# A change to a kernel

A Trainium2 kernel in raw Bass. Each change is traced through the code before it is run; then its result is given, and at the end why.

## The inputs

From the reference program:

~~~python
kernel_name = 'mk_metaformer_d2_conv_nhwc1024_r4_0cff22'
~~~

The reference program's inputs, by name, type and shape:

~~~text
x: float32 [4, 24, 16, 256]
L0_conv_W_qkv: float32 [256, 768]
L0_conv_W_proj: float32 [256, 256]
L0_conv_b_proj: float32 [256]
L0_ffn_gate_w: float32 [256, 8]
L0_ffn_gate_b: float32 [8]
L0_ffn_w1: float32 [8, 256, 1024]
L0_ffn_b1: float32 [8, 1024]
L0_ffn_w2: float32 [8, 1024, 256]
L0_ffn_b2: float32 [8, 256]
L1_conv_W_qkv: float32 [256, 768]
L1_conv_W_proj: float32 [256, 256]
L1_conv_b_proj: float32 [256]
L1_ffn_router_w: float32 [256, 8]
L1_ffn_W1: float32 [8, 256, 1344]
L1_ffn_b1: float32 [8, 1344]
L1_ffn_W2: float32 [8, 672, 256]
L1_ffn_b2: float32 [8, 256]
~~~

## The kernel

This version passes the check below. Parts that the changes do not touch are left out, as marked.

~~~python
from contextlib import ExitStack
import concourse.bass as bass
from concourse import mybir
F32 = mybir.dt.float32
F32R = mybir.dt.float32r
BF16 = mybir.dt.bfloat16
I32 = mybir.dt.int32
ALU = mybir.AluOpType
ACT = mybir.ActivationFunctionType
AX = mybir.AxisListType
P = 128
B, N, PIX, C = 4, 24, 16, 256
BN = B * N
TOKENS = B * N * PIX
TILES = TOKENS // P
KC = C // P
HEADS, HD = 16, 16
HPH = P // HD
GROUP = 4
HGROUPS = HEADS // GROUP
NPT = P // PIX
E, TOPK = 8, 2
# ... lines 23 to 26 left out
TABLE = MAX_BLOCKS + 3
TAB = MAX_BLOCKS + MAX_BLOCKS % 2
ROW_CHUNKS = 4
BUSY_LOAD, BUSY_TOP, BUSY_LIST, BUSY_GATHER, BUSY_LAYER, BUSY_LAST, BUSY_CHUNK = 32, 28, 16, 12, 4, 4, 5
XT_BANKS = (2, 3, 7, 0, 1, 4)
EARLY_PAIRS = (1, 2)
HELD_SPLIT = 10
SLOTS = 3
V_BANKS = (6, 7, 4)
FOLD_MM, FOLD = 3, 7
PIECES = 4
# ... lines 38 to 48 stand in the diff
LN_EPS = (1e-6, 1e-5)
class LayerSems:
    def __init__(self, sem, L):
        self.conv_in = sem(f"conv_in_{L}")
        self.route_in = sem(f"route_in_{L}")
# ... lines 54 to 88 left out
        self.seeded = sem(f"seeded_{L}")
# ... lines 90 to 96 left out
        self.xT_lo = sem(f"xT_lo_{L}")
        self.h_mm = sem(f"h_mm_{L}")
        self.silu = sem(f"silu_{L}")
        self.h = sem(f"h_{L}")
        self.hT_mm = sem(f"hT_mm_{L}")
# ... lines 102 to 108 stand in the diff
        self.e_sb = sem(f"e_sb_{L}")
        self.added = sem(f"added_{L}")
        self.y_moved = sem(f"y_moved_{L}")
        self.raw_ready = sem(f"raw_ready_{L}")
        self.first_hi = sem(f"first_hi_{L}")
        self.pool_split = sem(f"pool_split_{L}")
        self.w_hi = sem(f"w_hi_{L}")
        self.w_lo = sem(f"w_lo_{L}")
        self.moe_done = sem(f"moe_done_{L}")
def metaformer(nc, x, conv_w, ffn_w, out):
    with ExitStack() as ctx:
        def sb(name, shape, dt=F32):
            return ctx.enter_context(nc.sbuf_tensor(name, shape, dt))
        def sem(name):
            return ctx.enter_context(nc.semaphore(name))
        banks = ctx.enter_context(nc.psum_tensor("banks", [P, 8, 512], F32))
        bank = [banks[:, i, :] for i in range(8)]
        w_hi = sb("w_hi", [P, SLOTS, SLOT_WORDS], F32R)
        w_lo = sb("w_lo", [P, SLOTS, SLOT_WORDS], F32R)
        raw = sb("raw", [P, 2, SLOT_WORDS])
# ... lines 129 to 136 left out
        hT_hi = sb("hT_hi", [P, 8, P], F32R)
        hT_lo = sb("hT_lo", [P, 8, P], F32R)
        xT_hi = sb("xT_hi", [P, KC, P], F32R)
        xT_lo = sb("xT_lo", [P, KC, P], F32R)
        h_sb = sb("h_sb", [P, 1024])
        blk_hot = sb("blk_hot", [P, PAIRS, TAB], BF16)
        region_a_rest = sb("region_a_rest", [P, 4096 - 2 * 1024 - 2 * C - 1024 - PAIRS * TAB // 2])
        with nc.sbuf_tensor("region_b", [P, KC * TOKENS], F32) as region_b:
            pass
        expert_io = sb("expert_io", [P, KC * TOKENS - PAIRS * P // 2])
        onehot_row = sb("onehot_row", [P, PAIRS, P], BF16)
        wqkv = sb("wqkv", [P, KC, 3 * C + E])
# ... lines 149 to 155 stand in the diff
        probs = region_a[0:BN, 0:HEADS * BN].rearrange("p (h m) -> p h m", h=HEADS)
        qmask = region_a[:, 1536:1536 + HEADS * BN].rearrange("p (h n) -> p h n", h=HEADS)
        o_sb = region_a[0:BN, :].rearrange("p (q c) -> p q c", q=PIX)
        xnT = region_b[:, :].rearrange("p (k t) -> p k t", k=KC)
        outT = region_b[:, :].rearrange("p (k n q) -> p k n q", k=KC, q=PIX)
        v_sb = raw[0:BN, 1, 0:PIX * (C + E)].rearrange("p (q c) -> p q c", q=PIX)
# ... lines 162 to 206 left out
        tab_pieces = sb("tab_pieces", [1, TABLE], I32)
# ... lines 208 to 216 left out
        silu_g = expert_io[:, 2 * C:2 * C + FFN[1].chunk * 2]
# ... lines 218 to 222 left out
        ident = sb("ident", [P, P])
# ... lines 224 to 242 left out
        lay = [LayerSems(sem, L) for L in range(2)]
        made_seq = sem("made_seq")
# ... lines 245 to 260 left out
        part_in = [sem(f"part_in{i}") for i in range(PIECES)]
        raw_dma = [sem(f"raw_dma{i}") for i in range(2)]
# ... lines 263 to 265 left out
        def wait_xn(eng, s, tiles):
            eng.wait_ge(s.xn, min(tiles, ACT_TILES))
            if tiles > ACT_TILES:
                eng.wait_ge(s.xn_dve, tiles - ACT_TILES)
        def register(b):
            return not isinstance(b, int)
        def after(b, n):
            return register(b) or b >= n
        def y_sb(b):
            return y_rows[:, bass.ds((b % 2) * C, C)] if register(b) else y_rows[:, (b % 2) * C:(b % 2 + 1) * C]
        def col(tab, b):
            return tab[:, bass.ds(b, 1)] if register(b) else tab[:, b:b + 1]
# ... lines 278 to 291 left out
        def block_loop(eng, step, lead, tab=None, gates=None):
            blocks = block_count(eng)
# ... lines 294 to 297 left out
            if tab is not None:
                eng.wait_ge(tab, 3)
            steps(eng, 2, lead, blocks, step)
            for n in range(lead, 0, -1):
                step(blocks - n, ahead=False, left=n)
            step(blocks, ahead=False, last=True)
# ... lines 304 to 312 stand in the diff
            first, end = pieces
            def piece(i):
                with eng.If(first + i < end):
                    split(first + i)
                    if i + 1 < PIECES:
                        piece(i + 1)
                with eng.Else():
                    eng.nop()
            piece(0)
# ... lines 322 to 332 stand in the diff
                v = src.rearrange("(i p) c -> p i c", p=P)
                s = lay[L]
                for done, a, b in zip(x_in, (0, 2, 4, 8), (2, 4, 8, TILES)):
                    sp.dma_start(xres[:, a:b, :], v[:, a:b, :]).then_inc(done, 16)
            def load_conv(L):
                w_qkv, w_proj, b_proj = conv_w[L]
                sp.dma_start(wqkv[:, :, 0:3 * C], w_qkv.rearrange("(k p) n -> p k n", p=P)).then_inc(lay[L].conv_in, 16)
                sp.dma_start(wproj[:, :, 0:C], w_proj.rearrange("(k p) n -> p k n", p=P)).then_inc(lay[L].conv_in, 16)
                sp.dma_start(bproj[:, :], b_proj.partition_broadcast(P)).then_inc(lay[L].conv_in, 16)
            def load_route(L):
                router, router_b = ffn_w[L][0:2]
                sp.dma_start(wroute[:, :, :], router.rearrange("(k p) n -> p k n", p=P)).then_inc(lay[L].route_in, 16)
                sp.dma_start(b_col[:, :], conv_w[L][2].rearrange("(k p) -> p k", p=P), allow_slow_non_contiguous=True).then_inc(lay[L].route_in, 16)
                if router_b is not None:
                    sp.dma_start(broute[:, :], router_b.partition_broadcast(P)).then_inc(lay[L].route_in, 16)
            def load_seed(L, e):
# ... lines 349 to 355 stand in the diff
                sp.wait_ge(seed_dma, 16 * seeds[0])
                sp.sem_inc(seed_in, 1)
            def load_expert(L, e, half):
# ... lines 359 to 369 stand in the diff
                        sp.wait_ge(lay[L].w_lo, PIECES * (e - 2) + pieces)
                        if pieces == -(-f.wide // (WORDS[L] // PIECES)):
# ... lines 372 to 388 stand in the diff
                sp.wait_ge(raw_dma[half], 16 * loads[half])
                sp.sem_inc(lay[L].raw_ready, 1)
            loads = [0, 0]
            seeds = [0]
# ... lines 393 to 395 left out
            for L in range(2):
                s = lay[L]
                for e in range(SLOTS):
# ... lines 399 to 403 left out
                for g in range(3):
                    sp.wait_ge(s.xn2, 4 * (g + 1))
                    sp.dma_start(xn_v[:, 4 * g:4 * g + 4, :], xn2[:, 4 * g:4 * g + 4, :]).then_inc(s.store, 16)
                    sp.dma_start(dst[:, 4 * g:4 * g + 4, :], xres[:, 4 * g:4 * g + 4, :]).then_inc(s.store, 16)
                sp.wait_ge(s.store, 6 * 16)
# ... lines 409 to 415 left out
                sp.wait_ge(s.gathered, 16)
                load_expert(L, SLOTS + 1, 1)
                expert_loaded(L, 1)
                if L == 0:
                    load_conv(1)
                    sp.wait_ge(s.lg, 1)
# ... lines 422 to 425 left out
                for e in range(E - 2, E):
                    sp.wait_ge(s.w_lo, PIECES * e + 1)
                    load_seed(L, e)
                    seed_loaded()
                if L == 0:
                    sp.wait_ge(s.w_lo, PIECES * E)
                    load_expert(1, 0, 0)
                    sp.wait_ge(s.tab, 2)
                    blocks = block_count(sp)
                    sp.wait_ge(s.gated, blocks)
                    sp.wait_ge(s.added, 16 * (blocks - 2))
                    sp.sem_inc(s.moe_done, 1)
                    load_x(1, mid_dram)
            sp.wait_ge(lay[1].tab, 2)
            sp.wait_ge(lay[1].added, 16 * block_count(sp))
            sp.sem_inc(lay[1].moe_done, 1)
        @block.gpsimd
        def _(pool):
            cc = [0]
            def made(ins):
                cc[0] += 1
                ins.then_inc(made_seq, 1)
                pool.wait_ge(made_seq, cc[0])
# ... lines 449 to 468 left out
            made(pool.affine_select(out=after_or_at[:, :], in_=after_or_at[:, :], compare_op=ALU.is_ge, fill=0.0,
                                    base=0, pattern=[[-1, P]], channel_multiplier=1))
            made(pool.memset(ones[:, :], 1.0))
            made(pool.iota(iota_i[:, :], pattern=[[1, P]], base=0, channel_multiplier=0))
            made(pool.tensor_copy(iota[:, :], iota_i[:, :]))
            made(pool.tensor_scalar(expert_m8[:, :], iota[:, 0:E], float(E), None, ALU.subtract))
            made(pool.iota(token_i[:, :], pattern=[[P, TILES]], base=0, channel_multiplier=0))
            made(pool.tensor_copy(tile_first[:, :], token_i[:, :]))
            made(pool.iota(token_i[:, 0:1], pattern=[[0, 1]], base=1, channel_multiplier=1))
            made(pool.tensor_copy(token_id[:, :], token_i[:, 0:1]))
            made(pool.tensor_copy(iota_bf[:, :], iota_i[:, :]))
# ... lines 480 to 487 stand in the diff
            for L in range(2):
                s = lay[L]
                w = WORDS[L] // PIECES
                for q in range(PIECES * SLOTS):
                    e, at = q // PIECES, slice((q % PIECES) * w, (q % PIECES + 1) * w)
                    pool.wait_ge(s.first_hi, q + 1)
                    if q == HELD_SPLIT:
# ... lines 495 to 500 stand in the diff
                pool.wait_ge(s.blk_hot, 1)
                blk_value(nc.gpsimd, 1, tile_first[:, :].unsqueeze(1).to_broadcast([P, TOPK, TILES])
                          ).then_inc(s.hot_blk, 1)
                pool.wait_ge(s.hot_blk, 1)
# ... lines 505 to 507 left out
                def gather(b):
                    if after(b, 2):
                        pool.wait_ge(s.xT_mm, b)
                        pool.wait_ge(s.gathered, 16 * (b - 1))
                        pool.tensor_copy(gcol[:, :], col(gather_tab, b)).then_inc(s.gcol, 1)
                        pool.wait_ge(s.gcol, b - 1)
                        pool.sem_inc(rows_go, 1)
                    rows = gcol[:, :] if after(b, 2) else gather_tab[:, b:b + 1]
                    pool.indirect_dma_start(out=xg if after(b, 1) else xg_first, out_offset=None, in_=xn_dram,
                                            in_offset=bass.IndirectOffsetOnAxis(ap=rows, axis=0)
                                            ).then_inc(s.gathered if after(b, 1) else s.gathered_first, 16)
                def scatter(b):
# ... lines 520 to 523 left out
                    pool.tensor_copy(scol[:, :], col(scatter_tab, b)).then_inc(s.scol, 1)
# ... lines 525 to 538 left out
                def last_scatter(b):
                    pool.wait_ge(s.gathered, 16 * b)
                    pool.tensor_copy(gcol[:, :], col(scatter_tab, b)).then_inc(s.scol, 1)
# ... lines 542 to 548 left out
                def step(b, ahead=True, last=False, left=0):
                    if ahead:
                        gather(b + 2)
                    if L == 0 and (last or left == 1):
                        return
                    if last:
                        last_scatter(b - 1)
                    elif after(b, 1):
                        scatter(b - 1)
                block_loop(pool, step, 2)
        @block.scalar
        def _(act):
            def high_pieces(L, p, end):
                s, f = lay[L], FFN[L]
# ... lines 563 to 569 stand in the diff
                s, f = lay[L], FFN[L]
                def first_high(p, end):
                    high_pieces(L, p, end)
                def deviations(g, second):
                    act.wait_ge(s.var, TILES * second + 4 * (g + 1))
                    nc.scalar.activation(std[:, 4 * g:4 * g + 4], mean_var[:, 4 * g:4 * g + 4, 1], ACT.Sqrt,
                                         bias=eps_col[:, second:second + 1]).then_inc(s.std, 1)
                def normalise(g):
                    act.wait_ge(s.rstd, g + 1)
                    for i in range(4 * g, 4 * g + 4):
                        nc.scalar.activation(xn[:, i, :], xres[:, i, :], ACT.Identity,
                                             bias=less_mean[:, i:i + 1], scale=rstd[:, i:i + 1]).then_inc(s.xn, 1)
# ... lines 582 to 591 left out
                def values_out(j):
                    if L == 1 and j == 0:
                        act.wait_ge(lay[0].store, 96)
                    for q in (2 * j, 2 * j + 1):
                        act.wait_ge(s.v_mm, q + 1)
                        nc.scalar.copy(v_sb[:, q, :], bank[V_BANKS[q % 3]][0:BN, 0:C + E]).then_inc(s.v, 1)
                def exponentials(g):
                    act.wait_ge(s.sub, g + 1)
                    for h in range(GROUP * g, GROUP * (g + 1)):
                        o = (h - GROUP * g) * BN
                        exps = nc.scalar.activation(probs[:, h, :], bank[g][0:BN, o:o + BN], ACT.Exp,
                                                    bias=less_max[:, h:h + 1], accum_out=row_sum[:, h:h + 1])
# ... lines 604 to 655 left out
                for g in range(3):
# ... lines 657 to 661 left out
                    for i in range(4 * g, 4 * g + 4):
                        nc.scalar.activation(xn2[:, i, :], xres[:, i, :], ACT.Identity,
                                             bias=less_mean[:, i:i + 1], scale=rstd[:, i:i + 1]).then_inc(s.xn2, 1)
                act.wait_ge(s.top2, 1)
                if L == 0:
# ... lines 667 to 673 stand in the diff
                        act.wait_ge(s.h_mm, f.chunks * b)
                    nc.scalar.copy(xT_hi[:, :, :], bank[7][:, 0:C].rearrange("p (k s) -> p k s", k=KC)
# ... lines 676 to 707 stand in the diff
                    for j in range(2):
                        if L == 0 and j == 1 and ahead:
                            e_next = expert_of(b + 1)
                            pieces = piece_range(act, b)
                        act.wait_ge(s.h_mm, f.chunks * b + j + 1)
                        if L == 0:
                            if after(b, 1):
                                act.wait_ge(s.hT_mm, 2 * b)
                            nc.scalar.activation(h_sb[:, f.chunk * j:f.chunk * (j + 1)], bank[j][:, 0:f.chunk],
                                                 ACT.Silu).then_inc(s.h, 1)
                        else:
                            if after(b, 1):
# ... lines 720 to 735 stand in the diff
                    high_pieces(1, 0, PIECES)
                    nc.scalar.activation(table_out[:, 4:5], all_ones[:, 0:1], ACT.Sqrt)
        @block.vector
        def _(dve):
# ... lines 740 to 744 left out
            for L in range(2):
                s, f = lay[L], FFN[L]
# ... lines 747 to 758 left out
                def reciprocals(g, second):
                    dve.wait_ge(s.std, 3 * second + g + 1)
                    tiles = slice(4 * g, 4 * g + 4)
                    chain(nc.vector.reciprocal(rstd[:, tiles], std[:, tiles]))
                    nc.vector.scalar_tensor_tensor(out=less_mean[:, tiles], in0=mean_var[:, tiles, 0], scalar=-1.0,
                                                   in1=rstd[:, tiles], op0=ALU.mult, op1=ALU.mult).then_inc(s.rstd, 1)
                def normalise(i, dst, done):
                    nc.vector.tensor_scalar(dst[:, i, :], xres[:, i, :], mean_var[:, i, 0:1], rstd[:, i:i + 1],
                                            ALU.subtract, ALU.mult).then_inc(done, 1)
                if L == 1:
                    dve.wait_ge(lay[0].std, 6)
                    dve.wait_ge(lay[0].xn2, TILES)
                    dve.wait_ge(lay[0].moe_done, 1)
                def x_here(j):
                    dve.wait_ge(x_in[(0, 1, 2, 2, 3, 3)[j]], 16 * (L + 1))
                    if L == 1:
                        tiles = slice(2 * j, 2 * j + 2)
# ... lines 776 to 811 left out
                for k in range(KC):
                    nc.vector.tensor_tensor(qmask[:, HPH * k:HPH * (k + 1), :],
                                            qk[:, 0, k, :].unsqueeze(1).to_broadcast([P, HPH, BN]),
                                            q_mask[:, :].unsqueeze(2).to_broadcast([P, HPH, BN]),
                                            ALU.mult).then_inc(s.qm, 1)
# ... lines 817 to 823 left out
                def sm_back(g):
                    dve.wait_ge(s.expd, g + 1)
                    chain(nc.vector.reciprocal(row_sum[:, heads(g)], row_sum[:, heads(g)]))
                    nc.vector.tensor_tensor(probs[:, heads(g), :], probs[:, heads(g), :],
                                            row_sum[:, heads(g)].unsqueeze(2).to_broadcast([BN, GROUP, BN]),
                                            ALU.mult).then_inc(s.attn, 1)
# ... lines 830 to 846 left out
                for g in range(3):
                    tiles = slice(4 * g, 4 * g + 4)
                    nc.vector.tensor_tensor(xres[:, tiles, :], xres[:, tiles, :],
                                            bproj[:, :].unsqueeze(1).to_broadcast([P, 4, C]), ALU.add).then_inc(s.b_added, 1)
# ... lines 851 to 876 left out
                def add_projected(j):
                    dve.wait_ge(s.y_mm, j + 1)
                    pair = slice(2 * (j % 4), 2 * (j % 4) + 2)
                    tiles = slice(2 * j, 2 * j + 2)
# ... lines 881 to 917 left out
                nc.vector.tensor_tensor(small[:, 0, :], m_top[:, 1, :], m_top[:, 0, :], ALU.subtract).then_inc(s.top2, 1)
# ... lines 919 to 977 left out
                chain(nc.vector.tensor_tensor(gate[:, 1, :], small[:, 0, :], gate[:, 0, :], ALU.mult))
                for v in range(2):
                    chain(nc.vector.tensor_copy(gate_part[:, v, :, :], gate[:, :, :]))
                    chain(nc.vector.tensor_tensor(gate[:, :, :], gate[:, :, :], gate_part[:, v, :, :], ALU.subtract))
# ... lines 982 to 999 stand in the diff
                    if after(b, 1):
                        dve.wait_ge(s.e_sb, b)
                    nc.vector.tensor_scalar(gated_bias[:, :], seed_row(L, e % SLOTS)[:, f.wide:f.wide + C],
                                            col(gate_tab, b), None, ALU.mult).then_inc(s.gated, 1)
# ... lines 1004 to 1007 left out
                done, due, free = blk_e[:, 1, :], blk_e[:, 2, 0:TABLE - 3], blk_e[:, 3, :]
                chain(nc.vector.tensor_scalar(free, tab_e[:, :], float(PIECES), float(PIECES * (E - SLOTS)), ALU.mult, ALU.min))
                chain(nc.vector.tensor_tensor_scan(done, ones[0:1, 0:TABLE], free, 0.0, ALU.add, ALU.min))
# ... lines 1011 to 1024 left out
                def last_onehot(b, n):
                    nc.vector.scalar_tensor_tensor(out=last_rel[:, n, :], in0=tile_first[:, :], scalar=-1.0,
                                                   in1=col(id_sb[:, 0, :], b).to_broadcast([P, TILES]),
                                                   op0=ALU.mult, op1=ALU.add).then_inc(last_hot, 1)
                    dve.wait_ge(last_hot, 2 * n + 1)
                    nc.vector.tensor_tensor(last_hots[n], iota[:, :].unsqueeze(1).to_broadcast([P, TILES, P]),
                                            last_rel[:, n, :].unsqueeze(2).to_broadcast([P, TILES, P]),
                                            ALU.is_equal).then_inc(last_hot, 1)
                def tables(b, ahead, last):
                    pieces = piece_range(dve, b) if ahead else None
                    if L == 0 and after(b, 1) and not last:
                        gate_bias(b - 1)
                    return pieces
                def step(b, ahead=True, last=False, left=0):
# ... lines 1039 to 1048 stand in the diff
                    if L == 1 and not last:
# ... lines 1050 to 1062 stand in the diff
                        dve.wait_ge(s.e_mm, b)
                        if after(b, 3):
                            dve.wait_ge(s.y_moved, b - 2)
# ... lines 1066 to 1072 stand in the diff
                            nc.vector.scalar_tensor_tensor(out=rows, in0=bank[6][:, 0:C],
                                                           scalar=col(gate_tab, b - 1), in1=gated_bias[:, :],
# ... lines 1075 to 1081 stand in the diff
        def _(pe):
            def product(out, hi, lo, w_high, w_low, first, last, onto=False):
                pe.matmul(out, hi, w_high, start=first, stop=False, skip_group_check=onto)
                pe.matmul(out, hi, w_low, start=False, stop=False, skip_group_check=onto)
                return pe.matmul(out, lo, w_high, start=False, stop=last, skip_group_check=onto)
            def keep_busy(n, bank_no):
                for _ in range(n):
                    pe.matmul(bank[bank_no][:, :], busy_in[:, :],
                              busy_in[:, :].unsqueeze(1).to_broadcast([P, 512 // P, P]), start=True, stop=True)
# ... lines 1091 to 1094 left out
            for L in range(2):
                s, f = lay[L], FFN[L]
                pe.wait_ge(s.route_in, 48 if L == 0 else 32)
                for k in range(KC):
                    mm = pe.matmul(bank[5][:, 0:E], all_ones[:, :], wroute[:, k, :], start=(k == 0), stop=(k == KC - 1))
                mm.then_inc(fold_mm, 1)
                for j in range(6):
                    wait_xn(pe, s, 2 * j + 2)
                    for i in range(2):
                        for k in range(KC):
                            mm = pe.transpose(bank[XT_BANKS[j]][:, (2 * i + k) * P:(2 * i + k + 1) * P],
                                              xn[:, 2 * j + i, k * P:(k + 1) * P], ident[:, :])
                    mm.then_inc(s.xnT_mm, 1)
                    if L == 0 and j == 1:
                        keep_busy(BUSY_CHUNK, 6)
                def values(j):
                    for q in (2 * j, 2 * j + 1):
# ... lines 1112 to 1115 left out
                        for k in range(KC):
                            of_pixel = xnT[:, k, :].rearrange("p (n q) -> p q n", q=PIX)[:, q, :]
                            mm = pe.matmul(bank[V_BANKS[q % 3]][0:BN, 0:C + E], of_pixel,
                                           wqkv[:, k, 2 * C:3 * C + E], start=(k == 0), stop=(k == KC - 1))
                        mm.then_inc(s.v_mm, 1)
                def scores(g):
# ... lines 1122 to 1124 left out
                    for h in range(GROUP * g, GROUP * (g + 1)):
                        o = (h - GROUP * g) * BN
                        mm = pe.matmul(bank[g][0:BN, o:o + BN], qmask[:, h, :], kT[:, h // HPH, :],
                                       start=False, stop=(h % GROUP == GROUP - 1))
                    mm.then_inc(s.s_mm, 1)
                def attn_transpose(g):
                    pe.wait_ge(s.attn, g + 1)
                    for h in range(GROUP * g, GROUP * (g + 1)):
                        o = (h - GROUP * g) * BN
                        mm = pe.transpose(bank[g][0:BN, o:o + BN], probs[:, h, :], ident[0:BN, 0:BN])
                    mm.then_inc(s.aT_mm, 1)
# ... lines 1136 to 1140 left out
                for v in range(2):
                    for m in range(KC):
                        for k in range(KC):
                            o = (KC * v + m) * BN
                            mm = pe.matmul(bank[5][:, o:o + BN], wqkv[:, k, v * C + m * P:v * C + (m + 1) * P],
                                           xm[:, :, k, :], start=(k == 0), stop=(k == KC - 1))
                mm.then_inc(s.qk_mm, 1)
# ... lines 1148 to 1155 left out
                for kd in range(KC):
                    for k in range(KC):
                        mm = pe.transpose(bank[5][:, (KC * kd + k) * P:(KC * kd + k + 1) * P],
                                          wproj[:, k, kd * P:(kd + 1) * P], ident[:, :])
                mm.then_inc(fold_mm, 1)
# ... lines 1161 to 1167 left out
                for k in range(KC):
                    mm = pe.matmul(bank[5][:, KC * E:KC * E + E], all_ones[:, :], b_route[:, k, :],
                                   start=(k == 0), stop=(k == KC - 1))
                mm.then_inc(fold_mm, 1)
# ... lines 1172 to 1178 left out
                for j in range(8):
# ... lines 1180 to 1182 left out
                    for h in (2 * j, 2 * j + 1):
                        o = (h - 2 * j) * C
                        mm = pe.matmul(bank[j % 4][0:BN, o:o + C], attnT[:, h, :], v_sb[:, :, h * HD:(h + 1) * HD],
                                       start=True, stop=True)
                    mm.then_inc(s.av_mm, 1)
                for j in range(8):
# ... lines 1189 to 1194 left out
                    for q in range(4):
                        mm = pe.transpose(bank[4 + j % 4][:, q * BN:(q + 1) * BN], o_sb[:, q0 + q, k * P:(k + 1) * P],
                                          ident[0:BN, 0:BN])
                    mm.then_inc(s.oT_mm, 1)
# ... lines 1199 to 1201 left out
                for j in range(6):
                    if j >= 4:
                        pe.wait_ge(s.attn, HGROUPS + j - 3)
                    for i in range(2):
                        n = NPT * (2 * j + i)
                        for k in range(KC):
                            mm = pe.matmul(bank[2 * (j % 4) + i][:, 0:C + E], outT[:, k, n:n + NPT, :], wproj[:, k, :],
                                           start=(k == 0), stop=(k == KC - 1))
                    mm.then_inc(s.y_mm, 1)
# ... lines 1211 to 1221 left out
                for j in range(PAIRS):
                    if j % (PAIRS // ROW_CHUNKS) == 0:
                        pe.wait_ge(s.hot_rows, j // (PAIRS // ROW_CHUNKS) + 2)
                    mm = pe.matmul(bank[5][:, 0:2 * TAB], onehot_row[:, j, :],
                                   onehot_blk[:, j, 0:2, :].rearrange("p v b -> p (v b)"),
                                   start=(j == 0), stop=(j == PAIRS - 1))
                mm.then_inc(s.tab_mm, 1)
                for n in range(4):
                    pe.matmul(bank[n][:, :], busy_in[:, :],
                              busy_in[:, :].unsqueeze(1).to_broadcast([P, 512 // P, P]), start=True, stop=True
# ... lines 1232 to 1234 left out
                def x_transpose(b):
                    rows = xg if after(b, 1) else xg_first
                    if after(b, 1):
                        pe.wait_ge(s.gathered, 16 * b)
                        pe.wait_ge(s.xT_lo, b)
                    else:
                        pe.wait_ge(s.gathered_first, 16)
# ... lines 1242 to 1248 stand in the diff
                def first_product(b, e):
                    pe.wait_ge(s.xT_lo, b + 1)
# ... lines 1251 to 1258 stand in the diff
                                         low[:, k, cs], False, k == KC - 1, onto=True)
                        mm.then_inc(s.h_mm, 1)
                def h_transpose(b):
                    for j in range(2):
# ... lines 1263 to 1284 stand in the diff
                        e_old = expert_of(b - 1)
                    e_new = expert_of(b + 1)
                    x_transpose(b + 1)
                    if after(b, 1):
# ... lines 1289 to 1292 left out
                e_old, e_last = expert_of(blocks - 2), expert_of(blocks - 1)
# ... lines 1294 to 1297 left out
                for j in range(PAIRS):
                    mm = pe.matmul(bank[6][:, 0:3 * TAB], onehot_row[:, j, :],
                                   onehot_blk[:, j, 2:5, :].rearrange("p v b -> p (v b)"),
                                   start=(j == 0), stop=(j == PAIRS - 1))
                mm.then_inc(s.tab_mm, 1)
# ... lines 1303 to 1306 left out
                def last_rows(j, n):
                    for i in range(2):
                        mm = pe.matmul(bank[XT_BANKS[j]][:, i * C:(i + 1) * C], last_hots[n][:, 2 * j + i, :], last_y[n],
# ... lines 1310 to 1334 left out
def kernel(**inputs):
# ... lines 1336 to 1347 left out
    ffn_w = [(d['L0_ffn_gate_w'], d['L0_ffn_gate_b'], d['L0_ffn_w1'], d['L0_ffn_b1'], d['L0_ffn_w2'], d['L0_ffn_b2']),
# ... lines 1349 to 1352 left out
~~~

## The check

Each version is built for the chip and then run in the instruction-level simulator with its race detector on. The run must end, and the outputs must be finite and agree with the reference within bounds. A version can fail by a data race, a semaphore race, a deadlock, NaN or inf, wrong values, a read of memory that it has not written, or a refusal by the build. The simulator fills memory that was never written with NaN and refuses most reads of bytes that still belong to an earlier tile. The race detector takes semaphore waits and drains, with what follows from them, as order. Queue order serves between TensorE's matmuls and transposes, except in the row-tile case below; on another engine it does not order a compute instruction's write after an earlier compute instruction's read, whatever the distance. It also counts as data races, when nothing orders them, two engines on one PSUM bank and 32-partition quadrant, reads included; two matmuls from different row tiles of one tiling mode into one bank and quadrant; and two Pool instructions in which different Q7 cores both read or both write the same 16 partitions, the cores being counted from each operand's start partition. A wait on an engine's compute instruction covers its earlier compute instructions. Most reads of SBUF or PSUM bytes last written under another tensor's name are refused, padding included.

## Change 1, to the kernel above

~~~diff
--- before.py
+++ after.py
@@ -38,11 +38,14 @@
 NEG = -1.0e30
 BIG_ROW = 4096
 class Ffn:
-    def __init__(self, wide, kt, kh, chunk):
-        self.wide, self.kt, self.kh, self.chunk, self.chunks = wide, kt, kh, chunk, wide // chunk
-        self.bias_row = int(kh < P)
-        self.seed_wide = wide + (0 if self.bias_row else C)
-FFN = [Ffn(wide=1024, kt=8, kh=128, chunk=512), Ffn(wide=1344, kt=6, kh=112, chunk=336)]
+    def __init__(self, wide, full, tail, first_tiles, chunk):
+        self.wide, self.full, self.tail, self.chunk, self.chunks = wide, full, tail, chunk, wide // chunk
+        self.kt = full + int(tail > 0)
+        self.hidden = full * P + tail
+        self.tiles = (slice(0, first_tiles), slice(first_tiles, self.kt))
+        self.seed_wide = wide + (0 if tail else C)
+FFN = [Ffn(wide=1024, full=8, tail=0, first_tiles=4, chunk=512), Ffn(wide=1344, full=5, tail=32, first_tiles=2, chunk=336)]
+STACK_LOW, STACK_BIAS_LOW, STACK_ROWS = 64, 96, 98
 WORDS = [KC * f.wide + f.kt * C for f in FFN]
 SLOT_WORDS = max(WORDS)
 SEED_WIDE = max(f.seed_wide for f in FFN)
@@ -102,7 +105,7 @@
         self.hT_hi = sem(f"hT_hi_{L}")
         self.hT_lo = sem(f"hT_lo_{L}")
         self.e_mm = sem(f"e_mm_{L}")
-        if FFN[L].bias_row:
+        if FFN[L].tail:
             self.bias_hot = sem(f"bias_hot_{L}")
         else:
             self.gated = sem(f"gated_{L}")
@@ -149,7 +152,7 @@
         wproj = sb("wproj", [P, KC, C + E])
         bproj = sb("bproj", [P, C])
         gated_bias = sb("gated_bias", [P, C])
-        bias_rows = sb("bias_rows", [P, 2, P])
+        one_rows = sb("one_rows", [P, P])
         wroute = sb("wroute", [P, KC, E])
         broute = sb("broute", [P, E])
         xn = region_a[:, 0:TILES * C].rearrange("p (i c) -> p i c", i=TILES)
@@ -304,9 +307,9 @@
         def piece_range(eng, b):
             if not after(b, 2):
                 return None
-            first = eng.value_load(col(tab_pieces, b - 2), min_val=0, max_val=PIECES * (E - SLOTS))
-            end = eng.value_load(col(tab_pieces, b - 1), min_val=0, max_val=PIECES * (E - SLOTS))
-            return first, end
+            return pieces_before(eng, b - 1), pieces_before(eng, b)
+        def pieces_before(eng, b):
+            return eng.value_load(col(tab_pieces, b - 1), min_val=0, max_val=PIECES * (E - SLOTS))
         def for_pieces(eng, pieces, split):
             if pieces is None:
                 return
@@ -322,11 +325,20 @@
         def expert_views(w, L, slot):
             f = FFN[L]
             w1 = w[:, slot, 0:KC * f.wide].rearrange("p (k n) -> p k n", k=KC)
-            w2 = w[0:f.kh + f.bias_row, slot, KC * f.wide:KC * f.wide + f.kt * C].rearrange("p (k n) -> p k n", k=f.kt)
+            w2 = w[:, slot, KC * f.wide:KC * f.wide + f.kt * C].rearrange("p (k n) -> p k n", k=f.kt)
             return w1, w2
         def seed_row(L, slot):
             wide = FFN[L].seed_wide
             return seed_rows[:, 0:SLOTS * wide].rearrange("p (s n) -> p s n", s=SLOTS)[:, slot, :]
+        def piece_parts(L, q, low):
+            tail_words = C if FFN[L].tail else 0
+            w = (WORDS[L] - tail_words) // PIECES
+            parts = [(slice(0, P), bass.ds((q % PIECES) * w, w))]
+            if tail_words:
+                n = C // PIECES
+                rows = slice(STACK_LOW, STACK_BIAS_LOW + 1) if low else slice(0, STACK_ROWS)
+                parts.append((rows, bass.ds((q % PIECES) * n + PIECES * w, n)))
+            return parts
         @block.sync
         def _(sp):
             def load_x(L, src):
@@ -349,7 +361,7 @@
                 row, wide = seed_row(L, e % SLOTS), FFN[L].wide
                 sp.dma_start(row[:, 0:wide], ffn_w[L][3][e].partition_broadcast(P)).then_inc(seed_dma, 16)
                 seeds[0] += 1
-                if not FFN[L].bias_row:
+                if not FFN[L].tail:
                     sp.dma_start(row[:, wide:wide + C], ffn_w[L][5][e].partition_broadcast(P)).then_inc(seed_dma, 16)
                     seeds[0] += 1
             def seed_loaded():
@@ -359,11 +371,16 @@
                 f = FFN[L]
                 w1, w2 = expert_views(raw, L, half)
                 src1 = ffn_w[L][2][e].rearrange("(k p) n -> p k n", p=P)
-                src2 = ffn_w[L][4][e].rearrange("(k p) n -> p k n", p=f.kh)
+                src2 = ffn_w[L][4][e][0:f.full * P, :].rearrange("(k p) n -> p k n", p=P)
                 kt2 = f.kt // 2
                 parts = ((w1[:, 0, :], src1[:, 0, :], f.wide), (w1[:, 1, :], src1[:, 1, :], KC * f.wide),
-                         (w2[0:f.kh, 0:kt2, :], src2[:, 0:kt2, :], KC * f.wide + kt2 * C),
-                         (w2[0:f.kh, kt2:, :], src2[:, kt2:, :], WORDS[L]))
+                         (w2[:, 0:kt2, :], src2[:, 0:kt2, :], KC * f.wide + kt2 * C),
+                         (w2[:, kt2:f.full, :], src2[:, kt2:, :], WORDS[L]))
+                stacked = []
+                if f.tail:
+                    rest = ffn_w[L][4][e][f.full * P:, :]
+                    stacked = [(w2[n * f.tail:(n + 1) * f.tail, f.full, :], rest) for n in range(STACK_BIAS_LOW // f.tail)]
+                    stacked.append((w2[STACK_BIAS_LOW:STACK_ROWS, f.full, :], ffn_w[L][5][e].partition_broadcast(STACK_ROWS - STACK_BIAS_LOW)))
                 for part, (to, src, end) in enumerate(parts):
                     pieces = -(-end // (WORDS[L] // PIECES))
                     if e >= SLOTS + 2:
@@ -372,17 +389,13 @@
                             load_seed(L, e - 2)
                     elif 1 <= e <= SLOTS:
                         sp.wait_ge(lay[L].pool_split, PIECES * (e - 1) + pieces)
-                    bias = f.bias_row and part == 2
-                    if e < SLOTS:
-                        sp.dma_start(to, src).then_inc(part_in[part], 16)
-                        if bias:
-                            sp.dma_start(w2[f.kh:, 0, :], ffn_w[L][5][e:e + 1, :]).then_inc(part_in[part], 16)
-                    else:
-                        sp.dma_start(to, src).then_inc(raw_dma[half], 16)
-                        loads[half] += 1
-                        if bias:
-                            sp.dma_start(w2[f.kh:, 0, :], ffn_w[L][5][e:e + 1, :]).then_inc(raw_dma[half], 16)
-                            loads[half] += 1
+                    done = part_in[part] if e < SLOTS else raw_dma[half]
+                    sp.dma_start(to, src).then_inc(done, 16)
+                    if part == PIECES - 1:
+                        for to, src in stacked:
+                            sp.dma_start(to, src).then_inc(done, 16)
+                    if e >= SLOTS:
+                        loads[half] += 1 + len(stacked) * (part == PIECES - 1)
                     if e >= SLOTS + 2 and pieces == -(-f.wide // (WORDS[L] // PIECES)):
                         seed_loaded()
             def expert_loaded(L, half):
@@ -480,8 +493,7 @@
             if SLOT_WORDS > WORDS[0]:
                 made(pool.memset(raw[:, :, WORDS[0]:SLOT_WORDS], 0.0))
             made(pool.memset(gather_tab[:, TAB:TABLE], 0))
-            made(pool.memset(bias_rows[:, 0, :], 1.0))
-            made(pool.memset(bias_rows[:, 1, :], 0.0))
+            made(pool.memset(one_rows[:, :], 1.0))
             made(pool.memset(scan_keep[:, :, :], 1.0))
             made(pool.memset(scan_keep[:, :, 0:1], 0.0))
             pool.sem_inc(const_done, 1)
@@ -495,6 +507,12 @@
                         pool.wait_ge(x_part, L + 1)
                     if L == 1 and q == 0:
                         pool.wait_ge(last_hot, 4)
+                    if FFN[L].tail and q % PIECES == PIECES - 1:
+                        at = slice(at.start, WORDS[L] - C)
+                        stack = (slice(STACK_LOW, STACK_BIAS_LOW + 1), slice(WORDS[L] - C, WORDS[L]))
+                        pool.wait_ge(s.pool_split, q)
+                        made(pool.tensor_tensor(w_hi[stack[0], e, stack[1]], raw[stack[0], 0, stack[1]],
+                                                w_hi[stack[0], e, stack[1]].bitcast(F32), ALU.subtract))
                     pool.tensor_tensor(w_lo[:, e, at], raw[:, 0, at], w_hi[:, e, at].bitcast(F32), ALU.subtract
                                        ).then_inc(s.pool_split, 1)
                 pool.wait_ge(s.pool_split, PIECES * SLOTS)
@@ -563,7 +581,7 @@
                 w = WORDS[L] // PIECES
                 for q in range(p, end):
                     at = slice((q % PIECES) * w, (q % PIECES + 1) * w)
-                    there = (1 + (f.bias_row and q % PIECES == 2)) * (q // PIECES + 1)
+                    there = (5 if f.tail and q % PIECES == PIECES - 1 else 1) * (q // PIECES + 1)
                     act.wait_ge(part_in[q % PIECES], 16 * (SLOTS * L + there))
                     nc.scalar.copy(w_hi[:, q // PIECES, at], raw[:, 0, at]).then_inc(s.first_hi, 1)
             for L in range(2):
@@ -667,7 +685,9 @@
                     nc.scalar.activation(prob8[:, :, :], prob8[:, :, :], ACT.Exp).then_inc(s.exp8, 1)
                 nc.scalar.activation(small[:, 0, :], small[:, 0, :], ACT.Exp).then_inc(s.exp8, 1)
                 act.wait_ge(s.tab, 2)
-                half = f.kt // 2
+                if f.tail:
+                    nc.scalar.copy(bank[5][STACK_BIAS_LOW:P, 3 * P:4 * P], one_rows[STACK_BIAS_LOW:P, :]
+                                   ).then_inc(s.bias_hot, 1)
                 def xT_high(b):
                     act.wait_ge(s.xT_mm, b + 1)
                     if after(b, 1):
@@ -676,32 +696,30 @@
                                    ).then_inc(s.xT_hi, 1)
                 def expert_of(b):
                     return act.value_load(col(tab_e, b), min_val=0, max_val=E - 1)
-                def seed(b, e):
+                def seed(b, e, pair):
+                    chunks = slice(2 * pair, 2 * pair + 2)
                     act.wait_ge(seed_in, e + (E * L + 1))
                     if after(b, 1):
-                        act.wait_ge(s.h, 2 * b)
-                    nc.scalar.copy(banks[:, 0:f.chunks, 0:f.chunk],
-                                   seed_row(L, e % SLOTS)[:, 0:f.wide].rearrange("p (c n) -> p c n", c=f.chunks)
-                                   ).then_inc(s.seeded, 1)
+                        act.wait_ge((s.h, s.silu)[pair] if L else s.h, 2 * b)
+                    nc.scalar.copy(banks[:, chunks, 0:f.chunk], seed_row(L, e % SLOTS)[:, 0:f.wide]
+                                   .rearrange("p (c n) -> p c n", c=f.chunks)[:, chunks, :]).then_inc(s.seeded, 1)
                 def split(q, b):
                     act.wait_ge(s.e_mm, b - 1)
                     act.wait_ge(s.raw_ready, q // PIECES + 1)
-                    w = WORDS[L] // PIECES
-                    at = bass.ds((q % PIECES) * w, w)
-                    nc.scalar.copy(w_hi[:, (q // PIECES) % SLOTS, at], raw[:, (q // PIECES) % 2, at]
-                                   ).then_inc(s.w_hi, 1)
+                    for rows, at in piece_parts(L, q, 0):
+                        copy = nc.scalar.copy(w_hi[rows, (q // PIECES) % SLOTS, at], raw[rows, (q // PIECES) % 2, at])
+                    copy.then_inc(s.w_hi, 1)
                 def step(b, ahead=True, last=False, left=0):
                     if after(b, 1):
                         for j in range(2):
                             act.wait_ge(s.hT_mm, 2 * b - 1 + j)
-                            if f.bias_row and not register(b) and b == 1 and j == 0:
-                                nc.scalar.copy(hT_hi[96:P, 0, :], bias_rows[96:P, 0, :]).then_inc(s.bias_hot, 1)
-                                nc.scalar.copy(hT_lo[96:P, 0, :], bias_rows[96:P, 1, :]).then_inc(s.bias_hot, 1)
-                                act.wait_ge(s.bias_hot, 2)
+                            if f.tail and not register(b) and b == 1 and j == 1:
+                                act.wait_ge(s.bias_hot, 1)
                             if after(b, 2):
                                 act.wait_ge(s.e_mm, b - 1)
-                            nc.scalar.copy(hT_hi[0:f.kh, half * j:half * (j + 1), :],
-                                           bank[4 + j][0:f.kh, 0:half * P].rearrange("p (k s) -> p k s", s=P)
+                            part = f.tiles[j]
+                            nc.scalar.copy(hT_hi[:, part, :], bank[4 + j][:, 0:(part.stop - part.start) * P]
+                                           .rearrange("p (k s) -> p k s", s=P)
                                            ).then_inc(s.hT_hi, 1)
                     if last:
                         return
@@ -720,16 +738,21 @@
                                 act.wait_ge(s.h, 2 * b)
                             nc.scalar.activation(silu_g[:, f.chunk * j:f.chunk * (j + 1)], bank[2 + j][:, 0:f.chunk],
                                                  ACT.Silu).then_inc(s.silu, 1)
+                            if ahead and j == 0:
+                                e_next = expert_of(b + 1)
                     if not ahead:
                         return
                     if L == 1:
-                        e_next = expert_of(b + 1)
+                        seed(b + 1, e_next, 1)
                         pieces = piece_range(act, b)
                     xT_high(b + 1)
-                    seed(b + 1, e_next)
-                    for_pieces(act, pieces, lambda q: split(q, b))
+                    seed(b + 1, e_next, 0)
+                    if after(b, 2):
+                        for_pieces(act, pieces, lambda q: split(q, b))
                 act.wait_ge(swept, 4 * (L + 1))
-                seed(0, expert_of(0))
+                e_first = expert_of(0)
+                for pair in range(L, -1, -1):
+                    seed(0, e_first, pair)
                 xT_high(0)
                 block_loop(act, step, 1, s.tab)
                 if L == 0:
@@ -982,18 +1005,18 @@
                 nc.vector.tensor_copy(gate_part[:, 2, :, :], gate[:, :, :]).then_inc(s.blk_hot, 1)
                 dve.wait_ge(s.pool_split, PIECES * SLOTS)
                 dve.sem_inc(s.w_lo, PIECES * SLOTS)
-                half = f.kt // 2
                 def xT_low(b):
                     dve.wait_ge(s.xT_hi, b + 1)
                     nc.vector.tensor_tensor(xT_lo[:, :, :], bank[7][:, 0:C].rearrange("p (k s) -> p k s", k=KC),
                                             xT_hi[:, :, :].bitcast(F32), ALU.subtract).then_inc(s.xT_lo, 1)
                 def split(q):
                     dve.wait_ge(s.w_hi, q + 1)
-                    w = WORDS[L] // PIECES
-                    at = bass.ds((q % PIECES) * w, w)
                     slot = (q // PIECES) % SLOTS
-                    nc.vector.tensor_tensor(w_lo[:, slot, at], raw[:, (q // PIECES) % 2, at],
-                                            w_hi[:, slot, at].bitcast(F32), ALU.subtract).then_inc(s.w_lo, 1)
+                    for n, (rows, at) in enumerate(piece_parts(L, q, 1)):
+                        low = (w_lo, w_hi)[n][rows, slot, at]
+                        less = nc.vector.tensor_tensor(low, raw[rows, (q // PIECES) % 2, at],
+                                                       w_hi[rows, slot, at].bitcast(F32), ALU.subtract)
+                    less.then_inc(s.w_lo, 1)
                 def gate_bias(b):
                     e = dve.value_load(col(tab_e, b), min_val=0, max_val=E - 1)
                     dve.wait_ge(seed_in, e + (E * L + 1))
@@ -1039,10 +1062,15 @@
                     if after(b, 1):
                         for j in range(2):
                             dve.wait_ge(s.hT_hi, 2 * b - 1 + j)
-                            part = slice(half * j, half * (j + 1))
-                            nc.vector.tensor_tensor(hT_lo[0:f.kh, part, :],
-                                                    bank[4 + j][0:f.kh, 0:half * P].rearrange("p (k s) -> p k s", s=P),
-                                                    hT_hi[0:f.kh, part, :].bitcast(F32), ALU.subtract
+                            part = f.tiles[j]
+                            if f.tail and j == 1:
+                                rows = slice(f.tail, 2 * f.tail)
+                                nc.vector.tensor_tensor(hT_hi[rows, f.full, :], bank[5][rows, 3 * P:4 * P],
+                                                        hT_hi[rows, f.full, :].bitcast(F32), ALU.subtract)
+                                part = slice(part.start, f.full)
+                            nc.vector.tensor_tensor(hT_lo[:, part, :], bank[4 + j][:, 0:(part.stop - part.start) * P]
+                                                    .rearrange("p (k s) -> p k s", s=P),
+                                                    hT_hi[:, part, :].bitcast(F32), ALU.subtract
                                                     ).then_inc(s.hT_lo, 1)
                     if L == 0:
                         pieces = tables(b, ahead, last)
@@ -1050,13 +1078,20 @@
                         for j in range(2):
                             dve.wait_ge(s.silu, 2 * b + j + 1)
                             dve.wait_ge(s.h_mm, f.chunks * b + 3 + j)
+                            if j == 1:
+                                again = STACK_BIAS_LOW // f.tail - 1
+                                nc.vector.tensor_tensor(
+                                    h_sb[:, f.hidden:f.hidden + again * f.tail].rearrange("p (r n) -> p r n", r=again),
+                                    bank[1][:, f.chunk - f.tail:f.chunk].unsqueeze(1).to_broadcast([P, again, f.tail]),
+                                    silu_g[:, f.hidden - f.tail:f.hidden].unsqueeze(1).to_broadcast([P, again, f.tail]),
+                                    ALU.mult)
                             nc.vector.tensor_tensor(h_sb[:, f.chunk * j:f.chunk * (j + 1)], bank[j][:, 0:f.chunk],
                                                     silu_g[:, f.chunk * j:f.chunk * (j + 1)], ALU.mult
                                                     ).then_inc(s.h, 1)
+                            if ahead and after(b, 2):
+                                pieces = (pieces_before(dve, b - 1),) if j == 0 else (pieces[0], pieces_before(dve, b))
                     if ahead:
                         xT_low(b + 1)
-                    if L == 1:
-                        pieces = tables(b, ahead, last)
                     if L == 0 and (last or left == 1):
                         last_onehot(b - 1, int(last))
                     if after(b, 1):
@@ -1066,7 +1101,7 @@
                         rows = xg if last else y_sb(b - 1)
                         if L == 0 and (last or left == 1):
                             rows = last_y[int(last)]
-                        if f.bias_row:
+                        if f.tail:
                             nc.vector.tensor_scalar(rows, bank[6][:, 0:C], col(gate_tab, b - 1), None,
                                                     ALU.mult).then_inc(s.e_sb, 1)
                         else:
@@ -1075,7 +1110,7 @@
                                                            op0=ALU.mult, op1=ALU.add).then_inc(s.e_sb, 1)
                     if L == 0 and left == 1:
                         gate_bias(b)
-                    if ahead:
+                    if ahead and after(b, 2):
                         for_pieces(dve, pieces, split)
                 block_loop(dve, step, 1, gates=gates)
         @block.tensor
@@ -1242,7 +1277,6 @@
                     for k in range(KC):
                         mm = pe.transpose(bank[7][:, k * P:(k + 1) * P], rows[:, k * P:(k + 1) * P], ident[:, :])
                     mm.then_inc(s.xT_mm, 1)
-                half = f.kt // 2
                 order = (0, 1) if L == 0 else (2, 3, 0, 1)
                 def expert_of(b):
                     return pe.value_load(col(tab_e, b), min_val=0, max_val=E - 1)
@@ -1251,8 +1285,9 @@
                     pe.wait_ge(s.w_lo, e * PIECES + PIECES)
                     high, _ = expert_views(w_hi, L, e % SLOTS)
                     low, _ = expert_views(w_lo, L, e % SLOTS)
-                    pe.wait_ge(s.seeded, b + 1)
-                    for c in order:
+                    for n, c in enumerate(order):
+                        if n % 2 == 0:
+                            pe.wait_ge(s.seeded, (L + 1) * b + 1 + n // 2)
                         cs = slice(c * f.chunk, (c + 1) * f.chunk)
                         for k in range(KC):
                             mm = product(bank[c][:, 0:f.chunk], xT_hi[:, k, :], xT_lo[:, k, :], high[:, k, cs],
@@ -1263,22 +1298,28 @@
                         pe.wait_ge(s.h, 2 * b + 1 + j)
                         if after(b, 1):
                             pe.wait_ge(s.hT_lo, 2 * b - 1 + j)
-                        for k in range(half):
-                            o = (j * half + k) * f.kh
-                            mm = pe.transpose(bank[4 + j][0:f.kh, k * P:(k + 1) * P], h_sb[:, o:o + f.kh],
-                                              ident[:, :])
+                        for k in range(f.tiles[j].start, f.tiles[j].stop):
+                            rows, o = P, (k - f.tiles[j].start) * P
+                            tile = h_sb[:, k * P:(k + 1) * P]
+                            if k == f.full:
+                                rows = STACK_BIAS_LOW
+                                tile = h_sb[:, k * P:k * P + rows]
+                            mm = pe.transpose(bank[4 + j][0:rows, o:o + P], tile, ident[:, :])
                         mm.then_inc(s.hT_mm, 1)
                 def second_product(b, e):
                     _, high = expert_views(w_hi, L, e % SLOTS)
                     _, low = expert_views(w_lo, L, e % SLOTS)
                     if after(b, 1):
                         pe.wait_ge(s.e_sb, b)
-                    for k in range(f.kt):
-                        if k % half == 0:
-                            pe.wait_ge(s.hT_lo, 2 * b + 1 + k // half)
-                        rows = f.kh + (f.bias_row if k == 0 else 0)
-                        mm = product(bank[6][:, 0:C], hT_hi[0:rows, k, :], hT_lo[0:rows, k, :], high[0:rows, k, :],
-                                     low[0:rows, k, :], k == 0, k == f.kt - 1)
+                    for k in range(f.full):
+                        for j in range(2):
+                            if k == f.tiles[j].start:
+                                pe.wait_ge(s.hT_lo, 2 * b + 1 + j)
+                        mm = product(bank[6][:, 0:C], hT_hi[:, k, :], hT_lo[:, k, :], high[:, k, :], low[:, k, :],
+                                     k == 0, k == f.kt - 1)
+                    if f.tail:
+                        mm = pe.matmul(bank[6][:, 0:C], hT_hi[0:STACK_ROWS, f.full, :], high[0:STACK_ROWS, f.full, :],
+                                       start=False, stop=True)
                     mm.then_inc(s.e_mm, 1)
                 def step(b):
                     if after(b, 1):
~~~

### Trace

1. The hunks in order.
- `Ffn` becomes full and tail tiles. L0: kt 8, tiles (0:4),(4:8). L1: kt 6, hidden 672, tiles (0:2),(2:6). WORDS stay 4096 and 4224.
- The `bias_hot` condition becomes `tail`; `one_rows` [P,P] replaces `bias_rows`.
- `pieces_before` is factored out.
- `expert_views` w2 takes 128 rows; `piece_parts` is new (raw, w_hi, w_lo).
- SP: the condition for `load_seed`; w2 loads on 128 rows, four stacked DMAs in part 3, counts of `part_in` and `raw_dma`.
- Pool: memset of `one_rows`; in-place low part in w_hi rows 64:97.
- ACT: `part_in` threshold, ones into bank 5, seeds in pairs, two-part split, hT_hi copy.
- DVE: two-part split, in-place hT_hi rows 32:64, repeated tail in h_sb, earlier piece loads.
- PE: `seeded` waits by pair, 96-row transpose, one stacked 98-row matmul.

2. Arithmetic of the stack. Row groups of hT_hi tile 5 should be h_hi, h_lo, h_hi, ones. Row groups of w_hi tile 5 are W_hi (0:32), W_hi (32:64), W_lo (64:96), b_lo (96), b_hi (97). The sum is h_hi·W_hi + h_lo·W_hi + h_hi·W_lo + b_lo + b_hi, the same terms that `product` plus the bias gave. `range(96 // 32)` loads three copies, and `partition_broadcast(2)` loads rows 96 and 97.

3. Does h_sb hold three copies of the tail? Hidden 640:672 is bank[1] columns 304:336 times silu_g[640:672]. The new multiply writes h_sb[672:736], again = 2, inside 1024 columns. It has one PSUM and one SBUF input. PE then reads `h_sb[:, k * P:k * P + rows]` = 640:736 after `s.h` 2b+2, whose increment is on the later DVE instruction. The write over PE's previous read is ordered: DVE in step b has passed `hT_hi` 2b, which ACT raised after `hT_mm` 2b. At j=0 PE reads columns 0:256, inside the first 336.

4. Bank 5 and the ones. Tile 5 lands at o = (5-2)·128 = 384, rows 0:96; tiles 2 to 4 use columns 0:384. ACT writes rows 96:128, columns 384:512, so no later block overwrites them. Could PE's first j=1 transposes collide with that write in quadrant 3? PE waits `s.h` 2, DVE raised it after `s.silu` 2, and those Silus follow the copy on ACT, so a wait on them covers it. ACT reads the ones at b=1, j=1 behind `act.wait_ge(s.bias_hot, 1)`. Earlier use of bank 5 is `tab_mm`, ahead of `act.wait_ge(s.tab, 2)`; the lines that raise `tab` and the busy matmuls between are left out, so whether bank 5 is quiet there cannot be confirmed on the page. No printed line touches it.

5. hT_hi in place. DVE waits `hT_hi` 2b, then computes bank[5][32:64, 384:512] minus hT_hi[32:64,5]. Start 32 with 32 partitions is legal, and the element is read and written by one instruction. The `hT_lo` increment follows on DVE, so PE's wait 2b+2 at k=2 covers tile 5. ACT's next overwrite waits `e_mm` b-1, and that matmul followed PE's `hT_lo` wait. PE's next write to bank 5 waits `hT_lo` 2b. hT_lo tile 5 is unwritten now and `second_product` no longer reads it.

6. The accumulation group in bank 6: L1 starts at k=0, never has k==5 in the loop, and closes with `stop=True` on the stacked matmul. L0 closes at k=7. K=98 from partition 0 is one row tile. Operands are F32R and their producers write F32R.

7. Loads. In L1, parts end at 1344, 2688, 3456, 4224: w2[:,0:3], w2[:,3:5], then tile 5. `part_in[3]` gets 1+4 per expert; ACT waits 16·(3+5)=128, 208, 288 after L0's 48. The next expert's part 3 waits `pool_split` 4(e-1)+4, so increments of two experts cannot mix. `part_in[2]` is back to one each, and the threshold agrees. `loads[half]` adds 1,1,1,5 in L1, 1,1,1,1 in L0, matching the DMAs issued.

8. Rows 98:128 of tile 5 in raw slot 0 are read by the full-height first copy. Columns 3968:4096 hold L0 weights, and 4096:4224 the `made(pool.memset(raw[:, :, WORDS[0]:SLOT_WORDS], 0.0))` bytes. Both carry the name raw.

9. Piece sizes now differ: `load_expert` uses 1056, `piece_parts` uses 992 plus 64 tail columns. Does a load overwrite an unsplit column? Part 0 waits 2 pieces (1984 ≥ 1344), part 1 waits 3 (2976 ≥ 2688), parts 2 and 3 wait 4. The pieces cover 0:3968 and 3968:4224 completely, and L0 keeps 1024.

10. Pool. At q=3, 7, 11: wait `first_hi` q+1, wait `pool_split` q, then the rows 64:97 instruction (core 0 on 64:80), then `made` waits for it. The next instruction serves 64:80 with core 4. The Trainium skill's GPSIMD page says consecutive Pool instructions are no barrier between cores; both neighbours are separated by waits. The second covers columns 3168:3968. The in-place operands all start at 64.

11. Dynamic split. ACT copies rows 0:98, then `w_hi` rises; DVE writes w_lo, then w_hi[64:97], then `w_lo` rises. Both DVE inputs start at 64. Can ACT overwrite a w_hi slot before DVE's new write to it? Reloading expert e ≥ 5 needs `w_lo` 4(e-2)+pieces before `raw_ready`, which exceeds 4(e-3)+4, all pieces of the slot's old occupant. For e=3, 4 the occupants were split by Pool, and expert 3's load waits `pool_split` 12. PE reads the slot only after `w_lo` 4e+4.

12. Seeds. L1 initial order is pair 1, pair 0: `seeded` = 1, 2. Block 1 gives 3, 4. PE waits 2b+1 before banks 2,3 and 2b+2 before 0,1; order (2,3,0,1) agrees. L0 waits b+1 once. Pair 1 in step b writes banks 2,3 after `silu` 2(b+1); ACT had waited `h_mm` 4b+1 and 4b+2, so PE is done there, and only ACT reads them. Pair 0 waits `h` 2(b+1), covering DVE's reads including the repeated-tail one.

13. Does the earlier pair-1 seed deadlock? It waits `seed_in` for the expert of b+1. That seed comes from splits of earlier steps, since split(b) already followed the seed on ACT. Those need `e_mm` b-1 and DVE's earlier step, neither needing xT_high(b+1).

14. DVE pieces: j=0 gives column b-2, j=1 column b-1, as `piece_range` did. `e_next` is set at j=0 only when ahead. `if after(b, 2)` guards match the former None. Removed `tables` for L1 had done only the piece load, as `gate_bias` is L0 only.

15. Space shrinks by 512 bytes per partition. Extra register arithmetic in `piece_parts` is small; its allocation is not on the page.

16. No fault was found. The riskiest new access is the permanent ones block in bank 5; it is ordered with PE by `pe.wait_ge(s.h, 2 * b + 1 + j)` and with ACT's own read by `act.wait_ge(s.bias_hot, 1)`, with left-out lines around `tab` as the residual doubt. The forecast is a pass.

Verdict before the run: it passes the check (chance of passing: 80 in 100).

### Result

The version failed with a data race.

~~~text
RaceCondition: Serialization hazard (Pool instruction with Q7 core 4 reading SBUF partitions 64-79 then Pool instruction with Q7 core 0 reading SBUF partitions 64-79): the earlier instruction completes at semaphore $155 >= 416 and engine Pool has only waited for $155 >= 400 when the current instruction issues; two Q7 cores both reading, or both writing, the same 16 SBUF partitions at the same time can corrupt data and hang the Pool engine (seen on trn2 hardware). Make the Pool engine wait for the earlier instruction's completion before it issues the current one.
Earlier instruction:
I-637 :  PL DMACopy out=[dt.float32@mid_dram_set:[[256, 1536], [1, 256]]] in=[dt.float32@expert_io_set+256:[[1536, 128], [1, 256]], dt.int32@scol_set:[[1, 128], [1, 1]], R[Pool_val_1535_635]] queue=qPoolDynamic mode=Copy oob_is_err=False cce_op=AluOpType.add single_packet=False ant_dge_precooked=False  update:S[added_0]+=16
Current instruction:
I-647 :  PL TensorTensor wait:S[pool_split_1]>=3 out=[dt.float32r@w_hi_set+814976:[[12672, 33], [1, 256]]] in=[dt.float32@raw_set+544640:[[8448, 33], [1, 256]], dt.float32@w_hi_set+814976:[[12672, 33], [1, 256]]] op=AluOpType.subtract  update:S[made_seq]++1
~~~

## Trying a fix

The message pairs I-637, the last layer-0 scatter on Pool, with I-647, the change's new subtraction on w_hi rows 64:97. I-637 completes at added_0 >= 416, 26 scatters of 16; Pool has waited only for 400. By the message its core 4 reads partitions 64-79, while I-647 starts at 64 and gives them to core 0. `wait:S[pool_split_1]>=3` orders Pool's earlier compute instructions, not the scatter's completion, and step 10 checked only the neighbouring compute instructions. The full-height w_lo subtractions keep the same cores, so they met no hazard. The repair must order the last scatter's completion before the new instruction. SP raises moe_done of layer 0 only after `s.added` reaches `16 * (blocks - 2)`, which is every layer-0 scatter. That wait needs no block count on Pool. Pieces 7 and 11 pass the same place.

~~~diff
--- before.py
+++ after.py
@@ -511,4 +511,5 @@
                         at = slice(at.start, WORDS[L] - C)
                         stack = (slice(STACK_LOW, STACK_BIAS_LOW + 1), slice(WORDS[L] - C, WORDS[L]))
+                        pool.wait_ge(lay[0].moe_done, 1)
                         pool.wait_ge(s.pool_split, q)
                         made(pool.tensor_tensor(w_hi[stack[0], e, stack[1]], raw[stack[0], 0, stack[1]],
~~~

The wait orders all 26 counted scatters before the shifted-core instruction. SP reaches `moe_done` without layer-1 Pool work: `load_expert(1, 0, 0)` has no wait for it, and all layer-0 scatters are already issued, so no deadlock shows. The final gathers are ordered through `last_hot` 4 by way of PE. What remains is whether the detector follows the chain through SP, and a later fault this one hid, such as in bank 5. Both leave a moderate risk. Chance of passing: 77 in 100.

The patched version passed the check.

The run confirms that the chain from the last scatter through SP and `moe_done` to Pool is accepted as order. The patched version was not run on a chip. The wait cures the fault and keeps the stacked tail. `moe_done` also stands behind `sp.wait_ge(s.gated, blocks)`, so it orders somewhat more than the scatters, and piece 3 of layer 1's first split can no longer overlap them. Pieces 0 to 2 still can.

## Why change 1 failed

The deciding rule is the check's: two Pool instructions in which different Q7 cores read the same 16 partitions need a wait or an explicit Pool drain that shows the earlier one's completion, and a DMA issued from Pool is not shown complete by a wait on Pool's compute instructions alone. Before the change the full-height split started at partition 0, so each core served the same partitions as in the scatter.

The hazard class is real on trn2. Harm from this pair is unclear: the Trainium skill's DMA page has SDMA engines move the data and a pair of Q7 cores write descriptors. Its GPSIMD page has each core take instructions in turn, so the `pool_split_1` wait suggests that core 4's share of the scatter was already over. The check instead counts core 4 as reading until the DMA completes. No chip run settles it.

The trace in hindsight. Step 10 went wrong. It set core 0 against core 4 on 64:80, then closed with "both neighbours are separated by waits", as if only adjacent compute instructions could be outstanding. Here the last scatter, a DMA issued from Pool, stays open past Pool's later compute instructions, so the search had to run back to layer 0's scatters.

The printed code showed this. For layer 0, SP awaits the end of `added` in `sp.wait_ge(s.added, 16 * (blocks - 2))`, and `moe_done` is passed to DVE in `dve.wait_ge(lay[0].moe_done, 1)`. Ahead of the new instruction at piece 3, the layer 1 split prints `last_hot`, `first_hi` and `pool_split` waits for Pool, none of which visibly carries the last scatter's completion. The patched version gives Pool that `moe_done` wait too.

Step 16 named the bank 5 block as the riskiest access, although a Pool compute operand starting off partition 0, which no other printed line has, was the new kind of access.

To carry over. When a change moves the start partition of a Pool instruction's operand, list the earlier Pool instructions that may still be incomplete, indirect DMAs included. Keep those in which a different core reads 16 partitions that the new instruction reads, or writes 16 that it writes. For each, find the Pool wait that covers its completion, directly or through another engine.
